# A change to a kernel

A Trainium2 kernel in raw Bass. Each change is traced through the code before it is run; then its result is given, and at the end why.

## The inputs

From the reference program:

~~~python
kernel_name = 'mk_seq_postln_d1_jaxref_r8_557d6e'
~~~

The reference program's inputs, by name, type and shape:

~~~text
L0_attn_x: float32 [8, 512, 128]
L0_attn_Wq: float32 [128, 128]
L0_attn_Wk: float32 [128, 64]
L0_attn_Wv: float32 [128, 64]
L0_attn_Wo: float32 [128, 128]
L0_attn_lambda_q1: float32 [4]
L0_attn_lambda_k1: float32 [4]
L0_attn_lambda_q2: float32 [4]
L0_attn_lambda_k2: float32 [4]
L0_attn_rms_w: float32 [8]
L0_ffn_router_w: float32 [128, 8]
L0_ffn_router_b: float32 [8]
L0_ffn_w1: float32 [8, 128, 1024]
L0_ffn_w2: float32 [8, 512, 128]
~~~

## The kernel

This version passes the check below. Parts that the changes do not touch are left out, as marked.

~~~python
import math
from contextlib import ExitStack
import numpy as np
import concourse.bass as bass
from concourse import mybir
F32 = mybir.dt.float32
BF16 = mybir.dt.bfloat16
U32 = mybir.dt.uint32
I32 = mybir.dt.int32
ALU = mybir.AluOpType
ACT = mybir.ActivationFunctionType
AX = mybir.AxisListType
B, T, E = 8, 512, 128
P = 128
H, KVH = 16, 8
HD = E // H // 2
NI = T // P
NX = 8
FFN = 512
NF = FFN // P
LAMBDA_INIT = 0.8 - 0.6 * math.exp(-0.3 * 12)
RMS_EPS, LN_EPS = 1e-6, 1e-5
MASKED = -1e30
BIG = 3e38
MINUS_ONES = float(np.uint32(0xBF80BF80).view(np.float32))
Q_PART = [0, 0, 0, 1, 1, 2]
K_PART = [0, 1, 2, 0, 1, 0]
TERMS = len(Q_PART)
L = 64
NB = T // L
KROWS = TERMS * HD
MAXROWS = 3
VW = 2 * HD + 1
SUPER = KVH // 2
NS = B * SUPER
CH = [0, 8, 1, 7, 2, 6, 3, 5, 4]
NC = len(CH)
NU = 2 * NC
LAG = 2
PHASES = NS + LAG
STEPS = [(0, 1), (2, 3), (3, 2), (4, 5), (5, 4), (6, 7), (7, 6), (8, 8)]
PIECES = [(0, 0, 256), (0, 256, T), (2, 448, T), (1, 64, 288), (1, 288, T), (4, 384, T), (3, 128, T), (5, 192, T),
          (6, 320, T), (7, 256, T)]
PV_AT = {3: [0], 5: [1, 2], 6: [3], 7: [4, 5], 8: [6]}
PV_TAIL_AT = {0: [7], 1: [8, 9]}
NPV = len(PIECES)
NEWTON = 15
SLOT = 256
NSLOT = B * T // SLOT + NX - 1
NTILE = B * T // P
PAD = T + SLOT
REGION = B * T + PAD
GROUP_BATCH = [B - 3, B - 2, B - 1]
FULL = [-((NX * (SLOT - 1) - T * (b + 1)) // SLOT) for b in GROUP_BATCH[:2]]
COUNT = [FULL[0], FULL[1] - FULL[0], NSLOT - FULL[1]]
FIRST = [0, FULL[0], FULL[1]]
BLOCKS = B * T // P + NX - 1 - 2 * FULL[1]
SHORT = 2 * COUNT[2] - BLOCKS
PAIRS = COUNT[2] - SHORT
ORDER = list(range(COUNT[2]))
COLUMN = list(range(FIRST[2])) + [FIRST[2] + i for i in ORDER]
WIDE = [2] * FIRST[2] + [2 if i < PAIRS else 1 for i in ORDER]
def before(j, steps):
    return sum(steps(i) for i in range(j))
def ln_before(j):
    return before(j, lambda i: 2 + 3 * WIDE[i])
def norm_before(j):
    return before(j, lambda i: WIDE[i])
def roots_before(j):
    return before(j, lambda i: 1 + WIDE[i])
def outs_before(j, par):
    return before(j, lambda i: 16 * WIDE[i] if i % 2 == par else 0)
SORTED_ROWS = NX * REGION + PAD
RING = 4
XW = E + 2
PAIR_USES = [(2, "turn_max", 1), (4, "turn_ot", 3)]
BATCH_USES = [(6, "q", -4), (8, "q2", -4), (2, "k", -3), (6, "k2", -3), (2, "v", -2)]
FOR_DVE = ("wo", "router", "rank")
CHAIN = {"turn_attn": (8, 8), "wo": (9, 8), "norm": (10, 3), "turn_x1": (10, 8), "router": (11, 2),
         "chances": (11, 6), "rank": (12, 2), "sort": (12, 6)}
CHAIN_SHORT = {"turn_attn": (8, 2), "wo": (8, 4), "norm": (8, 5), "turn_x1": (9, 1), "router": (9, 3),
               "chances": (9, 4), "rank": (9, 6), "sort": (9, 7)}
CHAIN_USES = ["turn_attn", "wo", "turn_x1", "router", "rank"]
TAIL = [("turn_ot", NS - 1)] + [(name, B - 1) for name in CHAIN_USES]
TAIL_NO = {use: n for n, use in enumerate(TAIL)}
JOBS = {"weigh": (6, 10, 3), "guess": (7, 4, 5), "stats": (9, 17, 6), "choose": (11, 9, 8), "chance": (12, 0, 2),
        "place": (12, 8, 3)}
JOBS_SHORT = {"stats": (8, 9), "choose": (9, 7), "chance": (9, 12), "place": (9, 13)}
def jobs_at(g, u):
    for b in range(B - 1):
        for name, (lag, first, steps) in JOBS.items():
            if b == B - 2 and name in JOBS_SHORT:
                lag, first = JOBS_SHORT[name]
                if (SUPER * b + lag, first) == (g, u):
                    for k in range(steps):
                        yield name, b, k
            else:
                k = (g - SUPER * b - lag) * NU + u - first
                if 0 <= k < steps:
                    yield name, b, k
def chain_at(name, g, t):
    for b in range(B - 1):
        lag, slot = (CHAIN_SHORT if b == B - 2 else CHAIN)[name]
        if (SUPER * b + lag, slot) == (g, t):
            return b
    return None
def uses(g, t):
    found = []
    for slot, name, lag in PAIR_USES:
        if slot == t and 0 <= g - lag < NS and (name, g - lag) not in TAIL_NO:
            found.append((name, g - lag))
    for slot, name, lag in BATCH_USES:
        b = (g - lag) // SUPER
        if slot == t and (g - lag) % SUPER == 0 and 1 <= b < B:
            found.append((name, b))
    for name in CHAIN_USES:
        b = chain_at(name, g, t)
        if b is not None:
            found.append((name, b))
    return found
def rings():
    nat, st, nat_out, st_out = {}, {}, 0, 0
    nat_at, st_at = [], []
    for g in range(PHASES):
        for t in range(NC):
            if g < NS:
                for u in (2 * t, 2 * t + 1):
                    nat["max", g, u] = len(nat_at)
                    nat_out += 1
                    nat_at.append(nat_out)
            if 0 <= g - LAG < NS:
                for u in (2 * t, 2 * t + 1):
                    st["exp", g - LAG, u] = len(st_at)
                    st_out += 1
                    st_at.append(st_out)
            for name, n in uses(g, t):
                if name in FOR_DVE:
                    nat[name, n] = len(nat_at)
                    nat_out += 1
                    nat_at.append(nat_out)
                else:
                    st[name, n] = len(st_at)
                    st_out += 4 if name == "v" else 1
                    st_at.append(st_out)
    return nat, st, nat_at, st_at
NAT_NO, ST_NO, NAT_OUT, ST_OUT = rings()
NAT_RING, ST_RING = 3, 4
def build(nc, xT, x, wq, wv, wo, lam, rms, router_w, router_b, w12, c_rope, c_sign, c_ident, c_mask, c_tri, c_iota,
          c_rows, c_pad, out):
    with ExitStack() as ctx:
        def sb(name, shape, dt=F32):
            return ctx.enter_context(nc.sbuf_tensor(name, shape, dt))
        def bank(name, width=512):
            return ctx.enter_context(nc.psum_tensor(name, [P, width], F32))
        def sem(name):
            return ctx.enter_context(nc.semaphore(name))
        qk_parts = nc.dram_tensor("qk_parts", (B, 2, 2, SUPER * 2, TERMS, HD // 2, 4, T), BF16).ap()
        max_rows = nc.dram_tensor("max_rows", (NS, 2, 3, 2, 2, NB, L), BF16).ap()
        x_sorted = nc.dram_tensor("x_sorted", (SORTED_ROWS, XW), F32).ap()
        rope = sb("rope", [P, 4, T])
        ident = sb("ident", [P, P])
        bits = sb("bits", [P, 6, P], BF16)
# ... lines 163 to 191 left out
        mrest = sb("mrest", [P, 2, 2 * NB])
        msplit = sb("msplit", [P, 2, 3, 2 * NB], BF16)
        mturn = sb("mturn", [96, P], BF16)
        work = sb("work", [P, NU * T])
        prob = work[:, :].rearrange("p (i r t) -> p i r t", i=NC, r=2)
        ot = sb("ot", [P, T])
        on_s = sb("on_s", [P, NI, KVH, 2, 2 * VW])
        rl = sb("rl", [P, NI * KVH * 4])
        at = sb("at", [P, NI * KVH * 4, 2 * HD])
        dif = sb("dif", [P, NI * KVH * 2, 2 * HD])
        sq = sb("sq", [P, NI * KVH * 2, 2 * HD])
        ss = sb("ss", [P, NI * KVH * 2])
        nint = sb("nint", [P, NI * KVH * 2], I32)
        nv = sb("nv", [P, NI * KVH * 2])
        ny = sb("ny", [P, NI * KVH * 2])
        rinv = sb("rinv", [P, NI * KVH * 2])
        dn = sb("dn", [P, NI * KVH * 2, 2 * HD])
        dt_s = sb("dt_s", [P, T])
        xn = sb("xn", [P, NI, E])
        res = sb("res", [P, NI, E])
        bst = sb("bst", [P, NI, 6])
        bag = sb("bag", [P, NI, 2])
        vare = sb("vare", [P, NI])
        rstd = sb("rstd", [P, NI])
        x1t = sb("x1t", [P, T])
        x1_all = sb("x1_all", [P, NTILE, XW])
        BT = [P, NI, NX]
        logit = sb("logit", BT)
        less = sb("less", BT)
        chance = sb("chance", BT)
        coded = sb("coded", BT)
        chosen = sb("chosen", [P, 2, NI, NX], BF16)
        place_f = sb("place_f", BT)
        rmax = sb("rmax", [P, NI])
        rtop = sb("rtop", [P, NI])
        rsum = sb("rsum", [P, NI])
        pos_f = sb("pos_f", [P, NI])
        pos_u = sb("pos_u", [P, NTILE], U32)
        cnt4 = sb("cnt4", [P, NX])
        cnt = sb("cnt", [P, B + 1, NX], BF16)
        NG = max(COUNT)
        total = sb("total", [P, 3, NX])
        above = sb("above", [P, NX, 16])
        full = sb("full", [P, NX])
        upto = sb("upto", [P, NX, NX])
        cum = sb("cum", [P, NX])
        skip = sb("skip", [P, NX])
        moved = sb("moved", [P, NX])
        left = sb("left", [P, NX])
        used = sb("used", [P, 2, NX])
        row0 = sb("row0", [P, NX + 1])
        drow = sb("drow", [P, NX])
        last = sb("last", [P, NX + 1])
        dlast = sb("dlast", [P, NX])
        past = sb("past", [P, NG, NX])
        pm = sb("pm", [P, NG, NX])
        sums = sb("sums", [P, NG])
        sums2 = sb("sums2", [P, NG])
        es_f = sb("es_f", [P, NG])
        es_r = sb("es_r", [P, NG])
        base_f = sb("base_f", [P, NG])
        NL = COUNT[2]
        above2 = sb("above2", [P, 2, NX, 16])
        blocks = sb("blocks", [P, 2, NX])
        per2 = sb("per2", [P, 2, NX])
        upto2 = sb("upto2", [P, 2, NX, NX])
        cum2 = sb("cum2", [P, 2, NX])
        past2 = sb("past2", [P, 2, NL, NX])
        pm2 = sb("pm2", [P, 2, NL, NX])
        row02 = sb("row02", [P, 2, NX + 1])
        drow2 = sb("drow2", [P, 2, NX])
        base2 = sb("base2", [P, 2, NL])
        valid = sb("valid", [P, COUNT[2], SLOT // P], U32)
        es_i = sb("es_i", [P, NSLOT], I32)
        base_i = sb("base_i", [P, NSLOT], I32)
        pad_f = sb("pad_f", [P, NX])
        pad_i = sb("pad_i", [P, NX], I32)
        row_u = sb("row_u", [P, NSLOT, SLOT // P], U32)
        XS = RING * SLOT // P * XW
        wbuf = sb("wbuf", [P, RING, 3 * FFN])
        xr_flat = xr[:, :, :].rearrange("p i t -> p (i t)")
        xs = xr_flat[:, 0:XS].rearrange("p (n a d) -> p n a d", n=RING, a=SLOT // P)
        xst = xr_flat[:, XS:XS + 2 * SLOT].rearrange("p (n t) -> p n t", n=2)
        sa = sb("sa", [P, NF, SLOT])
        u_s = sb("u_s", [P, 2, NF, SLOT])
        ymix, ynorm = (sb(name, [P, 2, SLOT // P, E]) for name in ("ymix", "ynorm"))
        bst2 = sb("bst2", [P, SLOT // P, 6])
        bag2 = sb("bag2", [P, 2, SLOT // P, 2])
        var2 = sb("var2", [P, 2, SLOT // P])
        rstd2 = sb("rstd2", [P, 2, SLOT // P])
        shift2 = sb("shift2", [P, 2, SLOT // P])
        banks = [bank(f"bank{i}") for i in range(8)]
        nat_b, st_b, pv_b = banks[0:3], banks[3:7], banks[7]
        s_wq = sem("s_wq")
        s_wv = sem("s_wv")
        s_bits = sem("s_bits")
        s_sign = sem("s_sign")
        s_rope = sem("s_rope")
        s_const = sem("s_const")
        s_kminus = sem("s_kminus")
        s_xt = sem("s_xt")
        s_xn = sem("s_xn")
        s_half = sem("s_half")
        s_mzero = sem("s_mzero")
        s_vzero = sem("s_vzero")
        s_lam = sem("s_lam")
        s_lexp = sem("s_lexp")
        s_won = sem("s_won")
        s_first = sem("s_first")
        s_xr = sem("s_xr")
        s_split = [sem("s_split_q"), sem("s_split_k")]
        s_written = [sem("s_written_q"), sem("s_written_k")]
        s_vaug = sem("s_vaug")
        s_qd = [sem(f"s_qd{i}") for i in range(SUPER)]
        s_kd = [sem(f"s_kd{i}") for i in range(SUPER)]
        s_nat = sem("s_nat")
        s_nfree = sem("s_nfree")
        s_mt = sem("s_mt")
        s_msp = sem("s_msp")
        s_mw = sem("s_mw")
        s_mrow = [sem(f"s_mrow{i}") for i in range(SUPER)]
        s_st = sem("s_st")
        s_sfree = sem("s_sfree")
        s_pv = sem("s_pv")
        s_ot = sem("s_ot")
        s_rl = sem("s_rl")
        s_post = sem("s_post")
        s_rstd = sem("s_rstd")
        s_ss = sem("s_ss")
        s_newton = sem("s_newton")
        s_bn = sem("s_bn")
        s_x1 = sem("s_x1")
        s_tail = sem("s_tail")
        s_tfree = sem("s_tfree")
        s_zero = sem("s_zero")
        s_rt = sem("s_rt")
        s_rexp = sem("s_rexp")
        s_total = sem("s_total")
        s_pos = sem("s_pos")
        s_group = sem("s_group")
        s_es = sem("s_es")
        s_base = sem("s_base")
        s_valid = sem("s_valid")
        s_pad = sem("s_pad")
        s_spare = sem("s_spare")
        s_padded = sem("s_padded")
        s_scat = [sem(f"s_scat{i}") for i in range(3)]
        s_wg = [sem(f"s_wg{i}") for i in range(RING)]
        s_xs = [sem(f"s_xs{i}") for i in range(RING)]
        s_xturn = sem("s_xturn")
        s_xst = sem("s_xst")
        s_h = sem("s_h")
        s_silu = sem("s_silu")
        s_u = sem("s_u")
        s_y = sem("s_y")
        s_ln = sem("s_ln")
        s_rs2 = sem("s_rs2")
        s_norm = sem("s_norm")
        s_outs = [sem("s_outs0"), sem("s_outs1")]
        block = ctx.enter_context(nc.Block())
        RT_STEPS = 12
        def wait(eng, s, n):
            if not isinstance(n, int) or n > 0:
                eng.wait_ge(s, n)
        def nat_wait(eng, no):
            if no >= NAT_RING:
                eng.wait_ge(s_nfree, NAT_OUT[no - NAT_RING])
        def st_wait(eng, no):
            if no >= ST_RING:
                eng.wait_ge(s_sfree, ST_OUT[no - ST_RING])
        def place(name, n):
            if (name, n) in TAIL_NO:
                return pv_b, s_tail, TAIL_NO[name, n], s_tfree
            if name in FOR_DVE:
                return nat_b[NAT_NO[name, n] % NAT_RING], s_nat, NAT_NO[name, n], s_nfree
            return st_b[ST_NO[name, n] % ST_RING], s_st, ST_NO[name, n], s_sfree
        def emptied(eng, name, n):
            if (name, n) in TAIL_NO:
                eng.wait_ge(s_tfree, TAIL_NO[name, n] + 1)
            elif name in FOR_DVE:
                eng.wait_ge(s_nfree, NAT_OUT[NAT_NO[name, n]])
            else:
                eng.wait_ge(s_sfree, ST_OUT[ST_NO[name, n]])
        def batch_of(g, lag):
            b = (g - lag) // SUPER
            return b if (g - lag) % SUPER == 0 and 0 <= b < B else None
        def over(a, shape, axis):
            return a.unsqueeze(axis).to_broadcast(shape)
# ... lines 380 to 391 left out
        ALL_CONST = 16 * len(consts)
        TERMS_OF = [sorted(enumerate(parts_of), key=lambda of: of[1]) for parts_of in (Q_PART, K_PART)]
        PART_DONE = [1, 3, 4]
        HALF = [slice(0, T // 2), slice(T // 2, T)]
        def write_parts(eng, bn, a):
            for term, part in TERMS_OF[a]:
                wait(eng, s_split[a], 4 * bn + PART_DONE[part])
                eng.dma_start(qk_parts[bn, a, :, :, term].rearrange("f x d w t -> (f x) (d w) t"),
                              parts[:, a, part, :]).then_inc(s_written[a], 16)
        def group_of(s, r):
            return L * (s % SUPER // 2) + L // 2 * r
        def load_rows(eng, dst, s, a, done):
            for r in range(2):
                lo = group_of(s, r)
                eng.dma_start(dst[lo:lo + KROWS, s % 2].rearrange("p v j t -> p (v j t)"),
                              qk_parts[s // SUPER, a, :, 2 * (s % SUPER) + r].rearrange("f m d w t -> (m d) f (w t)"))\
                    .then_inc(done, 16)
        STORED = 16 * TERMS
        LOADED = 16 * 2
        MAXED = 16 * 2
        @block.sync
        def _(sp):
            def max_out(s):
                wait(sp, s_sfree, ST_OUT[ST_NO["turn_max", s]])
                for j in range(2):
                    sp.dma_start(max_rows[s, :, :, :, j].rearrange("r k v q l -> (r k v) q l"),
                                 mturn[:, L * j:L * j + L]).then_inc(s_mw, 16)
            def max_in(s):
                wait(sp, s_mw, 32 * (s + 1))
                for r in range(2):
                    lo = group_of(s, r) + KROWS
                    sp.dma_start(qd[lo:lo + MAXROWS, s % 2].rearrange("p v j t -> p (v j t)"),
                                 max_rows[s, r].rearrange("k v j q l -> k (v j q l)")).then_inc(s_mrow[s % SUPER], 16)
            sp.dma_start(xt_s[:, :], xT[:, 0]).then_inc(s_xt, 16)
            def operands(s):
                b, q = s // SUPER, s % SUPER
                if s >= SUPER:
                    wait(sp, s_st, ST_NO["exp", s - SUPER, NU - 1] + 1)
                for a, dst, done in ((1, kd, s_kd), (0, qd, s_qd)):
                    wait(sp, s_written[a], STORED * (b + 1))
                    load_rows(sp, dst, s, a, done[q])
# ... lines 433 to 459 left out
            def weights(j):
                if j in FIRST:
                    sp.wait_ge(s_es, FIRST.index(j) + 1)
                wait(sp, s_y, j - RING + 1)
                c = COLUMN[j]
                row = sp.value_load(es_i[0:1, c:c + 1], min_val=0, max_val=(NX - 1) * P)
                sp.dma_start(wbuf[:, j % RING, :], w12[bass.ds(row, P), :]).then_inc(s_wg[j % RING], 16)
# ... lines 467 to 493 left out
        def _(pe):
            def nat_bank(s, u):
                return nat_b[NAT_NO["max", s, u] % NAT_RING]
            def st_bank(s, u):
                return st_b[ST_NO["exp", s, u] % ST_RING]
            def mask(bk, lo, h, wide, table, first, step, cols, start):
                for c in range(2):
                    pe.matmul(bk[L * c:L * c + L, :].rearrange("p (n t) -> p n t", t=L)[:, first:first + step * (wide - 1) + 1:step, cols],
                              unit_h[lo:lo + L // 2, h, :], table[lo:lo + L // 2, h, 0:wide, cols],
                              start=start, stop=True, skip_group_check=not start)
            def nat_mask(s, u):
                i = CH[u // 2]
                bk, lo = nat_bank(s, u), group_of(s, u % 2)
                first, step, wide = (NB - 1 - i, i, 2) if 0 < i < NB else (NB - 1, 1, 1)
                mask(bk, lo, 0, wide, mask_h, first, step, slice(0, L), True)
                mask(bk, lo, 1, wide, mask_h, first, step, slice(L // 2, L), False)
            def nat_part(s, u, second):
                i = CH[u // 2]
                bk, lo, wa = nat_bank(s, u), group_of(s, u % 2), L * (NB - i)
                n, cols, keys = (i - 1, slice(wa, T), T - wa) if second else (NB - 1 - i, slice(0, wa), wa)
                for c in range(2):
                    m = pe.matmul(bk[L * c:L * c + L, cols], qd[lo:lo + KROWS, s % 2, second, c, L * n:L * n + L],
                                  kd[lo:lo + KROWS, s % 2, second, c, 0:keys],
                                  start=False, stop=True, skip_group_check=True)
                return m
            def st_mask(s, u):
                i = CH[u // 2]
                bk, lo = st_bank(s, u), group_of(s, 1 - u % 2)
                step, wide = (NB - i, 2) if 0 < i < NB else (NB, 1)
                mask(bk, lo, 1, wide, turned_h, 0, step, slice(0, L), True)
                mask(bk, lo, 0, wide, turned_h, 0, step, slice(0, L // 2), False)
            def st_part(s, u, second):
                i = CH[u // 2]
                bk, lo, wa = st_bank(s, u), group_of(s, 1 - u % 2), L * (NB - i)
                n, cols, queries = (NB - i, slice(wa, T), slice(wa, T)) if second else (i, slice(0, wa), slice(L * i, T))
                for c in range(2):
                    m = pe.matmul(bk[L * c:L * c + L, cols],
                                  kd[lo:lo + KROWS + MAXROWS, s % 2, second, c, L * n:L * n + L],
                                  qd[lo:lo + KROWS + MAXROWS, s % 2, second, c, queries],
                                  start=False, stop=True, skip_group_check=True)
                return m
# ... lines 535 to 578 left out
            def project(a, bk, cols):
                for c in range(4):
                    lo, f = 32 * c, c // 2
                    pe.matmul(bk[lo:lo + 32, cols], wq_s[:, 2 * a, lo:lo + 32], xr[:, 2 * f, cols], start=True, stop=False)
                for c in range(4):
                    lo, f = 32 * c, c // 2
                    m = pe.matmul(bk[lo:lo + 32, cols], wq_s[:, 2 * a + 1, lo:lo + 32], xr[:, 2 * f + 1, cols], start=False,
                                  stop=True)
                return m
            def project_v(bk):
                for i in range(NI):
                    m = pe.matmul(bk[:, L * i:L * i + L], xt_s[:, i * P:(i + 1) * P], wv_s[:, :], start=True, stop=True)
                return m
            def use(name, n):
# ... lines 593 to 619 left out
                elif name == "turn_x1":
                    wait(pe, s_x1, 4 * n + 4)
                    for i in range(NI):
                        m = pe.transpose(bk[:, i * P:(i + 1) * P], x1_all[:, NI * n + i, 0:E], ident[:, :])
                elif name == "router":
                    emptied(pe, "turn_x1", n)
# ... lines 626 to 671 left out
            def turn_x(j):
                k, n = j // RING, j % RING
                if j == 0:
                    wait(pe, s_sfree, ST_OUT[-1])
                wait(pe, s_xs[n], 16 * (k + 1))
                wait(pe, s_xst, j)
                for a in range(WIDE[j]):
                    m = pe.transpose(banks[4][:, a * P:(a + 1) * P], xs[:, n, a, 0:E], ident[:, :])
                m.then_inc(s_xturn, 1)
# ... lines 681 to 741 left out
        def _(act):
            nc.scalar.dma_start(wq_s[:, :, :], wq).then_inc(s_wq, 16)
            nc.scalar.dma_start(sign[:, :, :], c_sign).then_inc(s_sign, 16)
            nc.scalar.dma_start(rope[:, :, :], c_rope).then_inc(s_rope, 16)
            nc.scalar.dma_start(wv_s[:, :], wv).then_inc(s_wv, 16)
            def exp(s, u):
                pos, r = u // 2, 1 - u % 2
                no = ST_NO["exp", s, u]
                wait(act, s_st, no + 1)
                if s:
                    piece = max(n for n in range(NPV) if pos in STEPS[PIECES[n][0]])
                    wait(act, s_pv, NPV * (s - 1) + piece + 1)
                nc.scalar.activation(prob[:, pos, r, :], st_b[no % ST_RING][:, :], ACT.Exp,
                                     scale=HD ** -0.5).then_inc(s_sfree, 1)
            def take_v(src, bn, done):
                for j in range(2):
                    for h in range(2):
                        nc.scalar.activation(v_aug[L * j:L * j + L, bn % 2, :, h:NB:2, VW * j:VW * j + 2 * HD],
                                             src[L * h:L * h + L, 0:NI * L]
                                             .rearrange("p (i k v) -> p k i v", k=KVH, v=2 * HD),
                                             ACT.Copy).then_inc(done, 1)
# ... lines 763 to 793 left out
            def chances(b):
                wait(act, s_rt, RT_STEPS * b + 2)
                wait(act, s_rt, RT_STEPS * (b - 1) + 9)
                nc.scalar.activation(chance[:, :, :].rearrange("p i e -> p (i e)"),
                                     less[:, :, :].rearrange("p i e -> p (i e)"), ACT.Exp).then_inc(s_rexp, 1)
            def take_ot(s):
                wait(act, s_pv, NPV * (s + 1))
                nc.scalar.activation(ot[:, :], pv_b[:, :], ACT.Copy).then_inc(s_ot, 1)
            def part(a, k):
                if k == 0:
                    wait(act, s_first, a + 1)
                wait(act, s_split[a], 2 * k)
                nc.scalar.activation(parts[:, a, k, :], (banks[a][:, :], rest[:, a, :])[k], ACT.Copy)\
                    .then_inc(s_split[a], 1)
# ... lines 808 to 837 left out
            def normalise(j):
                n = j % RING
                wait(act, s_rs2, roots_before(j + 1))
                wait(act, s_outs[n % 2], outs_before(j, j % 2))
                for a in range(WIDE[j]):
                    nc.scalar.activation(ynorm[:, n % 2, a, :], ymix[:, n % 2, a, :], ACT.Identity,
                                         bias=shift2[:, n % 2, a:a + 1],
                                         scale=rstd2[:, n % 2, a:a + 1]).then_inc(s_norm, 1)
            def silu(j):
                for f in range(NF):
                    if (j, f) == (3, NF - 1):
                        chances(B - 1)
                    wait(act, s_h, NF * j + f + 1)
                    wait(act, s_u, NF * (j - 1) + f + 1)
                    nc.scalar.activation(sa[:, f, 0:P * WIDE[j]], banks[f][:, 0:P * WIDE[j]], ACT.Silu).then_inc(s_silu, 1)
# ... lines 853 to 870 left out
        def _(pool):
# ... lines 872 to 877 left out
                pool.memset(v_aug[L * j:L * j + L, :, :, :, VW * j + 2 * HD:VW * j + VW]
                            .rearrange("p b k n v -> p (b k n) v"), 1.0).then_inc(s_vzero, 1)
            def turn(bn, i):
                wait(pool, s_xt, 16 * (bn + 1))
                if i == 0 and bn > 1:
                    wait(pool, s_st, ST_NO["k2", bn - 1] + 1)
                nc.gpsimd.tensor_tensor(xr[:, i, :], xt_s[:, :], rope[:, i, :], ALU.mult).then_inc(s_xr, 1)
            def split(bn, a, k):
                wait(pool, s_split[a], 4 * bn + k)
                if k == 0:
                    wait(pool, s_sfree, ST_OUT[ST_NO[("q2", "k2")[a], bn]])
                if k != 1:
                    wait(pool, s_written[a], STORED * bn)
                if k == 0:
                    m = nc.gpsimd.tensor_copy(parts[:, a, 0, :], rot[:, a, :])
                elif k == 1:
                    m = nc.gpsimd.tensor_tensor(rest[:, a, :], rot[:, a, :], parts[:, a, 0, :], ALU.subtract)
                elif k == 2:
                    m = nc.gpsimd.tensor_copy(parts[:, a, 1, :], rest[:, a, :])
                else:
                    m = nc.gpsimd.tensor_tensor(parts[:, a, 2, :], rest[:, a, :], parts[:, a, 1, :], ALU.subtract)
                m.then_inc(s_split[a], 1)
            def split_max(s):
                src = mt[:, s % 2, :, :, :].rearrange("p r v q -> p r (v q)")
                n = 4 * s
                wait(pool, s_mt, 2 * (s + 1))
                if s:
                    wait(pool, s_sfree, ST_OUT[ST_NO["turn_max", s - 1]])
                nc.gpsimd.tensor_copy(msplit[:, :, 0, :], src).then_inc(s_msp, 1)
                wait(pool, s_msp, n + 1)
                nc.gpsimd.tensor_tensor(mrest[:, :, :], src, msplit[:, :, 0, :], ALU.subtract).then_inc(s_msp, 1)
                wait(pool, s_msp, n + 2)
                nc.gpsimd.tensor_copy(msplit[:, :, 1, :], mrest[:, :, :]).then_inc(s_msp, 1)
                wait(pool, s_msp, n + 3)
                nc.gpsimd.tensor_tensor(msplit[:, :, 2, :], mrest[:, :, :], msplit[:, :, 1, :], ALU.subtract)\
                    .then_inc(s_msp, 1)
            NH = NI * KVH * 2
            def over_total(b):
                wait(pool, s_rl, 3 * b + 3)
                wait(pool, s_post, 4 * b)
                nc.gpsimd.tensor_tensor(at[:, :, :],
                                        on_s[:, :, :, :, :].rearrange("p i k r (j v) -> p (i k r j) v", v=VW)
                                        [:, :, 0:2 * HD],
                                        rl[:, :].unsqueeze(2).to_broadcast([P, 2 * NH, 2 * HD]), ALU.mult)\
                    .then_inc(s_post, 1)
            def difference(b):
                wait(pool, s_post, 4 * b + 1)
                pair = at[:, :, :].rearrange("p (n j) v -> p n j v", j=2)
                nc.gpsimd.tensor_tensor(dif[:, :, :], pair[:, :, 0, :], pair[:, :, 1, :], ALU.add).then_inc(s_post, 1)
            def square(b):
                wait(pool, s_post, 4 * b + 2)
                nc.gpsimd.tensor_tensor(sq[:, :, :], dif[:, :, :], dif[:, :, :], ALU.mult).then_inc(s_post, 1)
            def inverse_root(b):
                n = NEWTON * b
                for k in range(3):
                    m = n + 3 + 4 * k
                    wait(pool, s_newton, m)
                    nc.gpsimd.tensor_tensor(ny[:, :], rinv[:, :], rinv[:, :], ALU.mult).then_inc(s_newton, 1)
                    wait(pool, s_newton, m + 1)
                    nc.gpsimd.tensor_tensor(ny[:, :], ny[:, :], nv[:, :], ALU.mult).then_inc(s_newton, 1)
                    wait(pool, s_newton, m + 2)
                    nc.gpsimd.tensor_scalar(ny[:, :], ny[:, :], 1.5, None, ALU.add).then_inc(s_newton, 1)
                    wait(pool, s_newton, m + 3)
                    nc.gpsimd.tensor_tensor(rinv[:, :], rinv[:, :], ny[:, :], ALU.mult).then_inc(s_newton, 1)
            def rms_norm(b):
                wait(pool, s_newton, NEWTON * (b + 1))
                wait(pool, s_post, 4 * b + 3)
                if b:
                    wait(pool, s_sfree, ST_OUT[ST_NO["turn_attn", b - 1]])
                nc.gpsimd.tensor_tensor(dn[:, :, :], dif[:, :, :],
                                        rinv[:, :].unsqueeze(2).to_broadcast([P, NH, 2 * HD]), ALU.mult)\
                    .then_inc(s_post, 1)
            def layer_norm(b):
                wait(pool, s_bn, 8 * b + 8)
                wait(pool, s_rstd, 2 * b)
                wait(pool, s_x1, 4 * b)
                nc.gpsimd.tensor_scalar(vare[:, :], bag[:, :, 1], LN_EPS, None, ALU.add).then_inc(s_rstd, 1)
                wait(pool, s_rstd, 2 * b + 1)
                nc.gpsimd.tensor_tensor(rstd[:, :], vare[:, :], half[:, 0:NI], ALU.pow).then_inc(s_rstd, 1)
                wait(pool, s_rstd, 2 * b + 2)
                for i in range(NI):
                    nc.gpsimd.tensor_scalar(x1_all[:, NI * b + i, 0:E], res[:, i, :], bag[:, i, 0:1], rstd[:, i:i + 1],
                                            ALU.subtract, ALU.mult).then_inc(s_x1, 1)
            def sort(b):
                wait(pool, s_x1, NI * (b + 1))
                pool.wait_ge(s_zero, 3)
                wait(pool, s_rt, RT_STEPS * b + 10)
                wait(pool, s_pos, b + 1)
                if b == B - 1:
                    wait(pool, s_padded, 16 * NX)
                for n in range(NI * b, NI * b + NI):
                    nc.gpsimd.indirect_dma_start(out=x_sorted,
                                                 out_offset=bass.IndirectOffsetOnAxis(pos_u[:, n:n + 1], 0),
                                                 in_=x1_all[:, n, :], in_offset=None)\
                        .then_inc(s_scat[max(0, b - GROUP_BATCH[0])], 16)
            pool.wait_ge(s_vzero, 3)
            for g in range(PHASES):
                for t in range(NC):
                    if t == 0 and 0 <= g - 1 < NS:
                        split_max(g - 1)
                    for a in range(2):
                        b = batch_of(g, a - 3)
                        if b and t < 4:
                            split(b, a, t)
                    b = batch_of(g, -4)
                    if b and t < 4:
                        turn(b, t)
                    b = batch_of(g, 6)
                    if b is not None:
                        if t == 6:
                            over_total(b)
                        if t == 7:
                            difference(b)
                    b = batch_of(g, 7)
                    if b is not None and t == 1:
                        square(b)
                    if b is not None and t == 5:
                        inverse_root(b)
                    if b is not None and t == 6:
                        rms_norm(b)
                    b = chain_at("norm", g, t)
                    if b is not None:
                        layer_norm(b)
                    b = chain_at("sort", g, t)
                    if b is not None:
                        sort(b)
            def scatter(j):
                pool.wait_ge(s_norm, norm_before(j + 1))
                for a in range(WIDE[j]):
                    nc.gpsimd.indirect_dma_start(out=out, out_offset=bass.IndirectOffsetOnAxis(row_u[:, j, a:a + 1], 0),
                                                 in_=ynorm[:, j % 2, a, :], in_offset=None)\
                        .then_inc(s_outs[j % 2], 16)
            def spread(j):
                par, w = j % 2, WIDE[j]
                pool.wait_ge(s_ln, ln_before(j + 1))
                wait(pool, s_norm, norm_before(j - 1))
                nc.gpsimd.tensor_tensor(rstd2[:, par, 0:w], var2[:, par, 0:w], half[:, 0:w], ALU.pow).then_inc(s_rs2, 1)
                pool.wait_ge(s_rs2, roots_before(j) + 1)
                for a in range(w):
                    nc.gpsimd.tensor_scalar(shift2[:, par, a:a + 1], bag2[:, par, a, 0:1], rstd2[:, par, a:a + 1],
                                            -1.0, ALU.mult, ALU.mult).then_inc(s_rs2, 1)
            pool.wait_ge(s_rstd, 2 * B - 1)
            nc.gpsimd.tensor_tensor(rstd[:, :], vare[:, :], half[:, 0:NI], ALU.pow).then_inc(s_rstd, 1)
            spread(0)
            spread(1)
            scatter(0)
            scatter(1)
            sort(B - 1)
            spread(2)
            spread(3)
            scatter(2)
            for j in range(4, NSLOT - 2):
                spread(j)
                scatter(j - 1)
            scatter(NSLOT - 3)
            spread(NSLOT - 2)
            spread(NSLOT - 1)
            scatter(NSLOT - 2)
            scatter(NSLOT - 1)
        @block.vector
        def _(dve):
            V = nc.vector
            V.memset(cnt[:, 0, :], 0.0).then_inc(s_zero, 1)
            V.memset(last[:, NX:NX + 1], 0.0).then_inc(s_zero, 1)
            V.memset(row0[:, NX:NX + 1], float(NX * REGION)).then_inc(s_mzero, 1)
            V.memset(row02[:, :, NX:NX + 1], float(NX * REGION)).then_inc(s_mzero, 1)
            def first_rest(a, k):
                wait(dve, s_split[a], 2 * k + 1)
                src, dst = ((banks[a][:, :], rest[:, a, :]), (rest[:, a, :], parts[:, a, 2, :]))[k]
                V.tensor_tensor(dst, src, parts[:, a, k, :], ALU.subtract).then_inc(s_split[a], 1)
            dve.wait_ge(s_sign, 16)
            dve.wait_ge(s_wq, 16)
            for a in range(2):
                V.tensor_tensor(wq_s[:, 2 * a + 1, :], wq_s[:, 2 * a + 1, :], sign[:, 0, :], ALU.mult)\
                    .then_inc(s_sign, 1)
            dve.wait_ge(s_rope, 16)
            dve.wait_ge(s_xt, 16)
            for i in range(4):
                V.tensor_tensor(xr[:, i, :], xt_s[:, :], rope[:, i, :], ALU.mult).then_inc(s_xr, 1)
            V.memset(mr[:, :, :, :, :].rearrange("p a r i n -> p (a r i n)"), -BIG).then_inc(s_mzero, 1)
            for a in range(2):
                for k in range(2):
                    first_rest(a, k)
            NH = NI * KVH * 2
            def head_constants():
# ... lines 1063 to 1072 left out
                V.tensor_scalar(wo_n[:, :], wo_s[:, :], rms_c[:, 0:1], None, ALU.mult).then_inc(s_won, 1)
                V.tensor_copy(x1_all[:, :, E + 1].bitcast(U32), io_token).then_inc(s_zero, 1)
            def first_guess(b, k):
                n = NEWTON * b
# ... lines 1077 to 1083 left out
                elif k == 2:
                    wait(dve, s_ss, 2 * b + 2)
                    V.tensor_scalar(nv[:, :], ss[:, :], -0.5, None, ALU.mult).then_inc(s_newton, 1)
                elif k == 3:
                    V.tensor_scalar(nint[:, :], ss[:, :].bitcast(I32), 1, None, ALU.logical_shift_right)\
                        .then_inc(s_newton, 1)
                else:
                    wait(dve, s_newton, n + 2)
                    V.tensor_scalar(rinv[:, :].bitcast(I32), nint[:, :], -1.0, float(0x5F3759DF), ALU.mult, ALU.add)\
                        .then_inc(s_newton, 1)
            def weigh(b, k):
                if k < 2:
                    emptied(dve, "turn_ot", SUPER * b + SUPER - 1)
                    i = slice(NI // 2 * k, NI // 2 * k + NI // 2)
                    V.reciprocal(rl[:, 2 * NH // 2 * k:2 * NH // 2 * (k + 1)],
                                 on_s[:, i, :, :, :].rearrange("p i k r (j v) -> p (i k r j) v", v=VW)[:, :, 2 * HD])\
                        .then_inc(s_rl, 1)
                else:
                    wait(dve, s_rl, 3 * b + 2)
                    second = rl[:, :].rearrange("p (n j) -> p n j", j=2)[:, :, 1]
                    V.tensor_scalar(second, second, lam_n[:, 0:1], None, ALU.mult).then_inc(s_rl, 1)
            def row_max(s, u):
                no, i = NAT_NO["max", s, u], CH[u // 2]
                if u < 2:
                    wait(dve, s_mt, 2 * (s - 1))
                wait(dve, s_nat, no + 1)
                V.tensor_reduce(mr[:, s % 2, u % 2, i, i:i + NB],
                                nat_b[no % NAT_RING][:, :].rearrange("p (n t) -> p n t", t=L), AX.X, ALU.max)\
                    .then_inc(s_nfree, 1)
            def pair_max(s):
                wait(dve, s_nfree, NAT_OUT[NAT_NO["max", s, NU - 1]])
                wait(dve, s_msp, 4 * (s - 2) + 2)
                V.tensor_reduce(mt[:, s % 2, :, 0, ::-1], mr[:, s % 2, :, 0:NB, 0:NB], AX.X, ALU.max).then_inc(s_mt, 1)
                V.tensor_reduce(mt[:, s % 2, :, 1, :], mr[:, s % 2, :, 1:NC, NB:2 * NB], AX.X, ALU.max).then_inc(s_mt, 1)
            def take(name, n):
                if name not in FOR_DVE:
                    return
                bk, done, no, free = place(name, n)
                wait(dve, done, no + 1)
                if name == "wo":
                    wait(dve, s_xn, 16 * (n + 1))
                    wait(dve, s_x1, 4 * n)
                    V.tensor_tensor(res[:, :, :], bk[:, :].rearrange("p (i d) -> p i d", i=NI), xn[:, :, :],
                                    ALU.add).then_inc(free, 1)
                elif name == "router":
                    wait(dve, s_rt, RT_STEPS * n)
                    V.tensor_tensor(logit[:, :, :], bk[:, :].rearrange("p (i d) -> p i d", i=NI)[:, :, 0:NX],
                                    over(rb_s[:, :], BT, 1), ALU.add).then_inc(free, 1)
                else:
                    if n in GROUP_BATCH:
                        V.tensor_copy(total[:, n - GROUP_BATCH[0], :], bk[:, NI * NX:NI * NX + NX]).then_inc(s_total, 1)
                    V.tensor_tensor(coded[:, :, :], bk[:, 0:NI * NX].rearrange("p (i e) -> p i e", i=NI),
                                    over(io_region, BT, 1), ALU.add).then_inc(free, 1)
            def stats(b, k):
                if k < NI:
                    emptied(dve, "wo", b)
                    V.bn_stats(bst[:, k, :], res[:, k, :]).then_inc(s_bn, 1)
                else:
                    wait(dve, s_bn, 8 * b + 4)
                    if k == NI:
                        dve.nop(nofuse=True)
                    for i in (2 * (k - NI), 2 * (k - NI) + 1):
                        V.bn_aggr(bag[:, i, :], bst[:, i, :]).then_inc(s_bn, 1)
            def choose(b, k):
                n, new = RT_STEPS * b, chosen[:, b % 2, :, :]
                wait(dve, s_rt, n + k)
                if k == 0:
                    emptied(dve, "router", b)
                    V.tensor_reduce(rmax[:, :], logit[:, :, :], AX.X, ALU.max).then_inc(s_rt, 1)
                elif k == 1:
                    wait(dve, s_rexp, b)
                    V.tensor_tensor(less[:, :, :], logit[:, :, :], over(rmax[:, :], BT, 2), ALU.subtract)\
                        .then_inc(s_rt, 1)
                elif k == 2:
                    V.tensor_tensor(coded[:, :, :], logit[:, :, :], over(rmax[:, :], BT, 2), ALU.is_equal)\
                        .then_inc(s_rt, 1)
                elif k == 3:
                    V.tensor_tensor(place_f[:, :, :], coded[:, :, :], over(io_code, BT, 1), ALU.mult).then_inc(s_rt, 1)
                elif k == 4:
                    V.tensor_reduce(rtop[:, :], place_f[:, :, :], AX.X, ALU.max).then_inc(s_rt, 1)
                elif k == 5:
                    V.tensor_tensor(new, place_f[:, :, :], over(rtop[:, :], BT, 2), ALU.is_equal).then_inc(s_rt, 1)
                elif k == 6:
                    V.tensor_reduce(cnt4[:, :], new.rearrange("p i e -> p e i"), AX.X, ALU.add).then_inc(s_rt, 1)
                else:
                    dve.wait_ge(s_zero, 3)
                    V.tensor_tensor(cnt[:, b + 1, :], cnt[:, b, :], cnt4[:, :], ALU.add).then_inc(s_rt, 1)
            def chance_of(b, k):
                wait(dve, s_rt, RT_STEPS * b + 8 + k)
                if k == 0:
                    wait(dve, s_rexp, b + 1)
                    V.tensor_reduce(rsum[:, :], chance[:, :, :], AX.X, ALU.add).then_inc(s_rt, 1)
                else:
                    V.reciprocal(x1_all[:, NI * b:NI * b + NI, E], rsum[:, :]).then_inc(s_rt, 1)
            def place_of(b, k):
                wait(dve, s_rt, RT_STEPS * b + 10 + k)
                if k == 0:
                    emptied(dve, "rank", b)
                    V.tensor_tensor(place_f[:, :, :], coded[:, :, :], chosen[:, b % 2, :, :], ALU.mult)\
                        .then_inc(s_rt, 1)
                elif k == 1:
                    V.tensor_reduce(pos_f[:, :], place_f[:, :, :], AX.X, ALU.add).then_inc(s_rt, 1)
                else:
                    V.tensor_copy(pos_u[:, NI * b:NI * b + NI], pos_f[:, :]).then_inc(s_pos, 1)
                    if b in GROUP_BATCH[:2]:
                        group(GROUP_BATCH.index(b))
            def job(name, b, k):
                if name == "weigh":
                    weigh(b, k)
                elif name == "guess":
                    first_guess(b, k)
                elif name == "stats":
                    stats(b, k)
                elif name == "choose":
                    choose(b, k)
                elif name == "chance":
                    chance_of(b, k)
                else:
                    place_of(b, k)
            group_steps = [0]
            def step(ins):
                group_steps[0] += 1
                ins.then_inc(s_group, 1)
                dve.wait_ge(s_group, group_steps[0])
            def group(i):
                j0, n, per = FIRST[i], COUNT[i], [P, COUNT[i], NX]
                wait(dve, s_total, i + 1)
                step(V.tensor_tensor(above[:, :, :], over(total[:, i, :], [P, NX, 16], 2),
                                     over(io_floor, [P, NX, 16], 1), ALU.is_gt))
                step(V.tensor_reduce(full[:, :], above[:, :, :], AX.X, ALU.add))
                if i:
                    step(V.tensor_tensor(full[:, :], full[:, :], used[:, i - 1, :], ALU.subtract))
                step(V.tensor_tensor(upto[:, :, :], over(full[:, :], [P, NX, NX], 1), io_upto, ALU.mult))
                step(V.tensor_reduce(cum[:, :], upto[:, :, :], AX.X, ALU.add))
                step(V.tensor_tensor(past[:, 0:n, :], over(cum[:, :], per, 1), over(io_j[:, 0:n], per, 2), ALU.is_le))
                step(V.tensor_reduce(es_f[:, 0:n], past[:, 0:n, :], AX.X, ALU.add))
                step(V.tensor_scalar(es_r[:, 0:n], es_f[:, 0:n], float(NX - 1), float(P), ALU.min, ALU.mult))
                V.tensor_copy(es_i[:, j0:j0 + n], es_r[:, 0:n]).then_inc(s_es, 1)
                step(V.tensor_tensor(skip[:, :], cum[:, :], full[:, :], ALU.subtract))
                shift_by = skip
                if i:
                    step(V.tensor_tensor(moved[:, :], skip[:, :], used[:, i - 1, :], ALU.subtract))
                    shift_by = moved
                step(V.scalar_tensor_tensor(row0[:, 0:NX], shift_by[:, :], -float(SLOT), io_region, ALU.mult, ALU.add))
                step(V.tensor_tensor(drow[:, :], row0[:, 1:NX + 1], row0[:, 0:NX], ALU.subtract))
                step(V.tensor_tensor(pm[:, 0:n, :], past[:, 0:n, :], over(drow[:, :], per, 1), ALU.mult))
                step(V.tensor_reduce(sums[:, 0:n], pm[:, 0:n, :], AX.X, ALU.add))
                step(V.scalar_tensor_tensor(base_f[:, 0:n], sums[:, 0:n], row0[:, 0:1], io_row[:, 0:n], ALU.add, ALU.add))
                step(V.tensor_scalar(sums2[:, 0:n], base_f[:, 0:n], float(NX * REGION), None, ALU.min))
                V.tensor_copy(base_i[:, j0:j0 + n], sums2[:, 0:n]).then_inc(s_base, 1)
                wait(dve, s_base, i + 1)
                step(V.tensor_scalar(left[:, :], skip[:, :], -1.0, float(n), ALU.mult, ALU.add))
                step(V.scalar_tensor_tensor(used[:, i, :], left[:, :], 0.0, full[:, :], ALU.max, ALU.min))
                if i:
                    step(V.tensor_tensor(used[:, i, :], used[:, i, :], used[:, i - 1, :], ALU.add))
                    step(V.tensor_tensor(pad_f[:, :], io_region, total[:, i, :], ALU.add))
                    V.tensor_copy(pad_i[:, :], pad_f[:, :]).then_inc(s_pad, 1)
            def last_experts():
                j0, n = FIRST[2], COUNT[2]
                thresholds, by_expert, by_slot = [P, 2, NX, 16], [P, 2, NX, NX], [P, 2, n, NX]
                dve.wait_ge(s_total, 3)
                step(V.tensor_tensor(above2[:, :, :, :], total[:, 2, :].unsqueeze(1).unsqueeze(3).to_broadcast(thresholds),
                                     over(io_two, thresholds, 2), ALU.is_gt))
                step(V.tensor_reduce(blocks[:, :, :], above2[:, :, :, :], AX.X, ALU.add))
                V.tensor_tensor(per2[:, 0, :], blocks[:, 0, :], used[:, 1, :], ALU.subtract)
                step(V.tensor_tensor(per2[:, 1, :], blocks[:, 1, :], blocks[:, 0, :], ALU.subtract))
                step(V.tensor_tensor(upto2[:, :, :, :], over(per2[:, :, :], by_expert, 2),
                                     io_upto.unsqueeze(1).to_broadcast(by_expert), ALU.mult))
                step(V.tensor_reduce(cum2[:, :, :], upto2[:, :, :, :], AX.X, ALU.add))
                step(V.tensor_tensor(past2[:, :, :, :], over(cum2[:, :, :], by_slot, 2), over(io_index[:, :, 0:n], by_slot, 3),
                                     ALU.is_le))
# ... lines 1255 to 1272 left out
            def valid_rows():
                n = COUNT[2]
                per, lanes = [P, n, NX], [P, n, SLOT // P]
                step(V.tensor_tensor(last[:, 0:NX], io_region, total[:, 2, :], ALU.add))
                step(V.tensor_tensor(dlast[:, :], last[:, 1:NX + 1], last[:, 0:NX], ALU.subtract))
                step(V.tensor_tensor(pm[:, 0:n, :], past[:, 0:n, :], over(dlast[:, :], per, 1), ALU.mult))
                step(V.tensor_reduce(sums[:, 0:n], pm[:, 0:n, :], AX.X, ALU.add))
                step(V.scalar_tensor_tensor(sums2[:, 0:n], sums[:, 0:n], last[:, 0:1], base_f[:, 0:n],
                                            ALU.add, ALU.subtract))
                V.tensor_tensor(valid[:, :, :], over(io_lane, lanes, 1), over(sums2[:, 0:n], lanes, 2), ALU.is_lt)\
                    .then_inc(s_valid, 1)
# ... lines 1284 to 1331 left out
            def last_variance():
                wait(dve, s_bn, 8 * B)
                wait(dve, s_rstd, 2 * b7)
                V.tensor_scalar(vare[:, :], bag[:, :, 1], LN_EPS, None, ALU.add).then_inc(s_rstd, 1)
            def last_norm():
                wait(dve, s_rstd, 2 * B)
                for i in range(NI):
                    V.tensor_scalar(x1_all[:, NI * b7 + i, 0:E], res[:, i, :], bag[:, i, 0:1], rstd[:, i:i + 1],
                                    ALU.subtract, ALU.mult).then_inc(s_x1, 1)
            def take_x(j):
                wait(dve, s_xturn, j + 1)
                wait(dve, s_h, NF * (j - 1))
                V.tensor_copy(xst[:, j % 2, 0:P * WIDE[j]], banks[4][:, 0:P * WIDE[j]]).then_inc(s_xst, 1)
            def mix(j):
# ... lines 1346 to 1355 left out
                for a in range(w):
                    V.scalar_tensor_tensor(ymix[:, par, a, :], banks[5 + par][:, a * P:(a + 1) * P],
                                           xs[:, n, a, E:E + 1], xs[:, n, a, 0:E], ALU.mult, ALU.add)\
                        .then_inc(s_ln, 1)
                wait(dve, s_ln, m + 1 + w)
                for a in range(w):
                    V.bn_stats(bst2[:, a, :], ymix[:, par, a, :]).then_inc(s_ln, 1)
                wait(dve, s_ln, m + 1 + 2 * w)
                dve.nop(nofuse=True)
# ... lines 1365 to 1368 left out
            def gate(j, blocks=range(NF), turn_next=True):
                for f in blocks:
                    if f == NF - 1 and turn_next and j + 1 < NSLOT:
                        take_x(j + 1)
                    wait(dve, s_silu, NF * j + f + 1)
                    if f == 0:
                        wait(dve, s_y, j - 1)
                    cols = P * WIDE[j]
                    V.tensor_tensor(u_s[:, j % 2, f, 0:cols], sa[:, f, 0:cols], banks[f][:, SLOT:SLOT + cols], ALU.mult)\
                        .then_inc(s_u, 1)
# ... lines 1379 to 1421 left out
def kernel(L0_attn_x, L0_attn_Wq, L0_attn_Wk, L0_attn_Wv, L0_attn_Wo, L0_attn_lambda_q1, L0_attn_lambda_k1,
# ... lines 1423 to 1439 left out
    cos, sin = np.cos(freqs).astype(f).T, np.sin(freqs).astype(f).T
    rope = np.stack([cos[0], sin[0], cos[1], sin[1]])
    sign = np.where(d.ravel() < 2, 1, -1)[None, None, :]
    before = (np.arange(P)[:, None] < np.arange(P)[None, :]).astype(f)
# ... lines 1444 to 1460 left out
    arrays = {
# ... lines 1462 to 1465 left out
        "rms": np.tile(np.asarray(L0_attn_rms_w), H)[:, None],
        "router_w": np.asarray(L0_ffn_router_w), "router_b": np.asarray(L0_ffn_router_b),
        "w12": np.concatenate([np.asarray(L0_ffn_w1), w2.reshape(NX, NF, P, E).transpose(0, 2, 1, 3)
                               .reshape(NX, P, NF * E)], 2).reshape(NX * P, 3 * FFN),
        "c_rope": np.broadcast_to(rope, (P,) + rope.shape), "c_sign": np.broadcast_to(sign, (P, 2, P)).astype(f), "c_ident": np.eye(P, dtype=f),
        "c_mask": np.concatenate([np.eye(P)[:, None], unit, causal, turned], 1).astype(ml_dtypes.bfloat16),
        "c_tri": np.stack([before, np.ones((P, P), f)], 1).astype(ml_dtypes.bfloat16), "c_iota": iota,
        "c_rows": spare.astype(np.uint32),
        "c_pad": np.zeros((PAD, XW), f),
    }
    arrays = {"in_" + k: np.ascontiguousarray(v) for k, v in arrays.items()}
    nc = bacc.Bacc("TRN2", target_bir_lowering=False, num_devices=1)
    args = [nc.dram_tensor(k, v.shape, mybir.dt.from_np(v.dtype), kind="ExternalInput").ap()
            for k, v in arrays.items()]
    args.append(nc.dram_tensor("out_dram", (B * T + NSLOT * SLOT, E), F32, kind="ExternalOutput").ap())
# ... lines 1481 to 1484 left out
~~~

## The check

Each version is built for the chip and then run in the instruction-level simulator with its race detector on. The run must end, and the outputs must be finite and agree with the reference within bounds. A version can fail by a data race, a semaphore race, a deadlock, NaN or inf, wrong values, a read of memory that it has not written, or a refusal by the build. The simulator fills memory that was never written with NaN and refuses most reads of bytes that still belong to an earlier tile.

## Change 1, to the kernel above

~~~diff
--- before.py
+++ after.py
@@ -72,7 +72,7 @@
     return before(j, lambda i: 16 * WIDE[i] if i % 2 == par else 0)
 SORTED_ROWS = NX * REGION + PAD
 RING = 4
-XW = E + 2
+XW = 3 * E // 2
 PAIR_USES = [(2, "turn_max", 1), (4, "turn_ot", 3)]
 BATCH_USES = [(6, "q", -4), (8, "q2", -4), (2, "k", -3), (6, "k2", -3), (2, "v", -2)]
 FOR_DVE = ("wo", "router", "rank")
@@ -274,7 +274,8 @@
         xst = xr_flat[:, XS:XS + 2 * SLOT].rearrange("p (n t) -> p n t", n=2)
         sa = sb("sa", [P, NF, SLOT])
         u_s = sb("u_s", [P, 2, NF, SLOT])
-        ymix, ynorm = (sb(name, [P, 2, SLOT // P, E]) for name in ("ymix", "ynorm"))
+        ymix, ynorm = (rope[:, 2 * i:2 * i + 2, :].rearrange("p n (a d) -> p n a d", a=T // E)[:, :, 0:SLOT // P, :]
+                       for i in range(2))
         bst2 = sb("bst2", [P, SLOT // P, 6])
         bag2 = sb("bag2", [P, 2, SLOT // P, 2])
         var2 = sb("var2", [P, 2, SLOT // P])
@@ -960,7 +961,7 @@
                                             ALU.subtract, ALU.mult).then_inc(s_x1, 1)
             def sort(b):
                 wait(pool, s_x1, NI * (b + 1))
-                pool.wait_ge(s_zero, 3)
+                pool.wait_ge(s_zero, 4)
                 wait(pool, s_rt, RT_STEPS * b + 10)
                 wait(pool, s_pos, b + 1)
                 if b == B - 1:
@@ -971,6 +972,8 @@
                                                  in_=x1_all[:, n, :], in_offset=None)\
                         .then_inc(s_scat[max(0, b - GROUP_BATCH[0])], 16)
             pool.wait_ge(s_vzero, 3)
+            pool.memset(x1_all[:, :, E + 2:XW], 0.0).then_inc(s_zero, 1)
+            pool.wait_ge(s_zero, 1)
             for g in range(PHASES):
                 for t in range(NC):
                     if t == 0 and 0 <= g - 1 < NS:
@@ -1166,7 +1169,7 @@
                 elif k == 6:
                     V.tensor_reduce(cnt4[:, :], new.rearrange("p i e -> p e i"), AX.X, ALU.add).then_inc(s_rt, 1)
                 else:
-                    dve.wait_ge(s_zero, 3)
+                    dve.wait_ge(s_zero, 4)
                     V.tensor_tensor(cnt[:, b + 1, :], cnt[:, b, :], cnt4[:, :], ALU.add).then_inc(s_rt, 1)
             def chance_of(b, k):
                 wait(dve, s_rt, RT_STEPS * b + 8 + k)
~~~

### Trace

1. The hunks in order.
 - `XW` goes from 130 to 192. It sizes `x_sorted`, `x1_all`, `c_pad`, `XS`, and the `xs` view of `xr`, and through `XS` sets the start of the `xst` view.
 - `ymix, ynorm` lose their own tensors and become views of `rope`.
 - `sort` waits `s_zero` 4 instead of 3.
 - Pool gets a memset of `x1_all[:, :, E + 2:XW]` that increments `s_zero`, then `pool.wait_ge(s_zero, 1)`.
 - `choose` waits `s_zero` 4 instead of 3.

2. Does the wider row still fit in `xr`? `XS = RING * SLOT // P * XW` = 4·2·192 = 1536 words. `xst` takes `2 * SLOT` = 512 more, ending at 2048. `xr_flat` holds 4·512 = 2048 words, as `turn` writes `xr[:, i, :]` for i 0..3 with T columns. The fit is exact, with no overlap.

3. SBUF space: `x1_all` goes from 32·130·4 = 16640 to 32·192·4 = 24576 bytes, up 7936. The two removed tensors each held 2·2·128·4 = 2048 bytes, so 4096 comes back. Net growth is 3840 bytes. Allocations are partly left out, so no total can be formed.

4. Are columns 130..191 written before the scatter reads them? `in_=x1_all[:, n, :]` now sends 192 words per row. Columns 0..127 come from `layer_norm` or `last_norm`, 128 from `chance_of`, 129 from the `io_token` copy, and 130..191 from the new memset. The memset covers all 32 tiles and ends at XW. `sort` on Pool waits for 4, the sum of DVE's three printed increments (`cnt`, `last`, the token copy) and Pool's one. Hence that read has its memset.

5. The `rope` views: `rope[:, 2*i:2*i+2, :]` splits 512 into 4 by 128 and keeps the first 2. `ymix` lies in rows 0 and 1, `ynorm` in rows 2 and 3, each [P, 2, 2, 128] with contiguous E. The two are disjoint. Could a late `turn` still read `rope`? The last is batch 7, with `batch_of(g, -4)` at g = 24. PHASES is 34. Batch 7's `xr` feeds its q2 and k2 projections, then its attention and its `s_scat`, which the expert rows need before `ymix` can be formed. The first MoE write comes downstream of those rotations. `mix` and the gather wait are partly left out, but the dependency on batch 7's sorted rows holds for the last group only. For slots 0..6 the printed `turn_x(0)` waits `s_sfree` at `ST_OUT[-1]`, after every rotation was consumed.

6. Can the waits for 4 hang? Pool reaches its memset after `s_vzero` 3, with no dependence on `choose`. DVE posts its first two increments at once. No cycle appears in the printed lines.

7. Which increment does `pool.wait_ge(s_zero, 1)` observe? DVE begins with `V.memset(cnt[:, 0, :], 0.0).then_inc(s_zero, 1)` and a second for `last`, with no wait before them. Pool's memset follows only `s_vzero`. Nothing orders the two engines here. If DVE is first, `s_zero` is 1 or 2 while Pool's memset is still unfinished, and the wait passes on DVE's increment. If Pool is first, it passes on its own. The value 1 therefore has two possible sources.

8. Was that already so before? The three earlier increments were all DVE's, and both readers waited for the full 3. The new 4 is likewise a full count, so each order of arrivals gives the same meaning. Only the wait for 1 is partial across two unordered engines. `s_split` and `s_rstd` also mix engines, but in them each increment is preceded by a wait for the previous value, so a count names one instruction.

9. Does the ambiguity damage data? The scatter in `sort` waits for 4, and no Pool instruction between reads columns 130 and up. Values would be right. The Trainium skill says engines run in parallel and synchronise only through semaphores, so no engine order rescues the wait.

10. Weighing: shapes, aliases, coverage and final counts close. The one fault is the wait for 1, which unordered DVE and Pool increments can each satisfy. It is there on every schedule and sits at the start of Pool's stream, so the forecast is that the detector reports a semaphore race on `s_zero`. The remaining doubt is whether a harmless early pass is reported.

Verdict before the run: it fails with a semaphore race (chance of passing: 14 in 100).

### Result

The version failed with a semaphore race.

~~~text
SemaphoreRace: Pool (I-17141) waits for semaphore $152 s_zero >= 1, which can be met by DVE (I-18378) (incremented it to 1) and also by Pool (I-17139) (incremented it to 3): on hardware the wait may pass after either.
~~~

## Trying a fix

Step 7 found this fault. I-17139 is Pool's new memset, I-17141 the added wait for 1, and I-18378 DVE's first increment; the memset's 3 follows both unwaited DVE memsets. No Pool instruction needs that partial wait: `sort` and `choose` wait for all four increments, so deleting it suffices.

~~~diff
--- before.py
+++ after.py
@@ -974,5 +974,4 @@
             pool.wait_ge(s_vzero, 3)
             pool.memset(x1_all[:, :, E + 2:XW], 0.0).then_inc(s_zero, 1)
-            pool.wait_ge(s_zero, 1)
             for g in range(PHASES):
                 for t in range(NC):
~~~

The two printed waits left on `s_zero` ask for 4, the sum of three DVE increments and one from Pool, so any order gives one meaning. The scatter still follows the memset through the wait in `sort`. The patch adds no space and no count. What remains is a fault hidden so far: a left-out wait on `s_zero`, or one guarding the wider `xr` views or the `rope` views. Chance of passing: 86 in 100.

The patched version passed the check.

The run confirms that with the wait deleted no race is left on `s_zero` and the outputs agree; the patched version was not run on a chip. The patch cures the fault: both printed waits left on `s_zero` take the full count of 4. It adds no order, and gives up only the added wait, keeping the wider rows, the memset and the `rope` views. The printed lines show no other place to mend.

## Why change 1 failed

The message reports a case of this rule: a wait for at least a count races when an increment that it did not count can meet it in place of one that it counted, and is ordered neither after the wait nor after the increments that it counted. Before the change all three printed increments were DVE's, and both printed waits took all 3, so none was left uncounted. When the added wait for 1 counts DVE's first increment, the increment of Pool's memset is left uncounted: the memset stands before the wait, and nothing orders its increment after DVE's.

On a chip the early pass would, by the printed lines, damage no data; a chip run was not made.

The trace in hindsight. The forecast of the trace was right. Step 7 decided it, and steps 8 and 10 hold on this point too: the full counts are unambiguous, and only the wait for 1 is partial. Step 9 adds that the values would stay right, because `sort` waits for 4.

Step 3 rested on left-out allocations and step 5 partly on the left-out `mix`. The failing run settles the doubt whether a harmless early pass is reported. The patched version passed with the wider rows and the `rope` views in place, so neither made a second fault that the check reports.

To carry over. When an increment from a second engine is added to a shared semaphore, check each wait on it. A count below the sum is safe only if each increment that it leaves out is ordered after the wait or after the increments that it counts, or cannot meet the wait in place of one that it counts; the full count means that all of them have come.
